# A change to a kernel

A Trainium2 kernel in raw Bass. Each change is traced through the code before it is run; then its result is given, and at the end why.

## The inputs

From the reference program:

~~~python
kernel_name = 'mk_macaron_d1_jaxref_r4_07f131'
~~~

The reference program's inputs, by name, type and shape:

~~~text
L0_attn_x: float32 [4, 1024, 256]
L0_attn_ln1_w: float32 [256]
L0_attn_ln2_w: float32 [256]
L0_attn_wq: float32 [256, 256]
L0_attn_wk: float32 [256, 256]
L0_attn_wv: float32 [256, 256]
L0_attn_wo: float32 [256, 256]
L0_attn_wi: float32 [256, 16]
L0_attn_bi: float32 [16]
L0_attn_wf: float32 [256, 16]
L0_attn_bf: float32 [16]
L0_attn_w_gate: float32 [256, 704]
L0_attn_w_up: float32 [256, 704]
L0_attn_w_down: float32 [704, 256]
L0_ffn_gate_W: float32 [8, 256]
L0_ffn_gate_b: float32 [8]
L0_ffn_wi_W: float32 [1024, 256]
L0_ffn_wi_b: float32 [1024]
L0_ffn_wo_W: float32 [256, 1024]
L0_ffn_wo_b: float32 [256]
L0_ffn_lora_A: float32 [8, 4, 256]
L0_ffn_lora_B: float32 [8, 1024, 4]
~~~

## The kernel

This version passes the check below. Parts that the changes do not touch are left out, as marked.

~~~python
import numpy as np
import concourse.bass as bass
import concourse.mybir as mybir
from concourse.alu_op_type import AluOpType as ALU
P = 128
N_SEQ, SEQ, D = 4, 1024, 256
TILES = 4
BLOCK = TILES * P
BLOCKS = N_SEQ * SEQ // BLOCK
DC = D // P
F = 1024
FT = F // P
E, R = 8, 4
ER = E * R
GW = E + ER
H, HD = 16, 16
HV = HD + 1
HH = P // HD
I = 704
IT = -(-I // P)
KI = D + 2 * H
QUAD = 4
NQ = H // QUAD
SLOTS = 6
STACK = SLOTS * HD
LS = 3 * ER
LS2 = LS + 2
F32, F32R, BF16 = mybir.dt.float32, mybir.dt.float32r, mybir.dt.bfloat16
ACT = mybir.ActivationFunctionType
AX_X = mybir.AxisListType.X
class Signal:
    def __init__(self, sem, per, step=1):
        self.sem, self.per, self.step = sem, per, step
    def at(self, run, count):
# ... lines 35 to 57 stand in the diff
        if steps:
            yield steps
def build(nc, a, out):
    from contextlib import ExitStack
    ctx = ExitStack()
    with ctx:
        def sb(name, shape, dt=F32):
            return ctx.enter_context(nc.sbuf_tensor(name, shape, dt))
        def sig(name, per=1, step=1):
            return Signal(ctx.enter_context(nc.semaphore(name)), per, step)
# ... lines 68 to 77 left out
        wo_h, wo_l = pair("wo", [P, FT, D])
# ... lines 79 to 89 left out
        ln2 = sb("ln2", [P, DC])
        x_in = sb("x_in", [P, TILES, D])
        x_mid = sb("x_mid", [P, TILES, D])
        x_out = sb("x_out", [P, TILES, D])
# ... lines 94 to 98 left out
        xT = sb("xT", [P, DC, BLOCK])
        xT_h, xT_l = pair("xT", [P, DC, BLOCK])
# ... lines 101 to 107 left out
        u_st = sb("u_st", [P, BLOCK], F32R)
        narrow = sb("narrow", [P, BLOCK])
        fT = narrow[0:H].rearrange("h (j t) -> h j t", j=TILES)
        fTz = narrow[32:32 + H].rearrange("h (j t) -> h j t", j=TILES)
        u_hi = narrow[2 * ER:LS]
        r_h = sb("r_h", [P, 2, BLOCK], F32R)
        r_l = sb("r_l", [P, 2, BLOCK], F32R)
        a_st = sb("a_st", [P, TILES, 6])
# ... lines 116 to 118 left out
        xc = sb("xc", [P, TILES, D])
        hn = sb("hn", [P, TILES, D])
        hT_h, hT_l = pair("hT", [P, DC, BLOCK])
        q32 = sb("q32", [P, DC, BLOCK])
        pa = sb("pa", [P, DC, BLOCK], BF16)
        pb = sb("pb", [P, DC, BLOCK], BF16)
        pc = sb("pc", [P, DC, BLOCK], BF16)
# ... lines 126 to 131 left out
        decay = sb("decay", [P, TILES * H + DC * TILES])
        dm = sb("dm", [P, NQ, QUAD * P])
        arena = sb("arena", [P, 2, H * BLOCK // 4])
# ... lines 135 to 143 left out
        yT_h, yT_l = pair("yT", [P, DC, P])
        th, gm = pt[:, 0], pt[:, 1]
        m_h = sb("m_h", [P, 2, BLOCK], F32R)
        m_l = sb("m_l", [P, 2, BLOCK], F32R)
        wo_b = y[:, 0]
        psum = [ctx.enter_context(nc.psum_tensor(f"bank{n}", [P, 512], F32)) for n in range(8)]
        T, U, A = psum[0:2], psum[2:4], psum[4:8]
        parts_d = nc.dram_tensor("parts_scratch", (2, 3, H, HD, BLOCK), BF16).ap()
        f_d = nc.dram_tensor("f_scratch", (TILES, NQ, QUAD * P), F32).ap()
        s_const = sig("const_loaded", 1, 16)
        s_early = [sig(f"early_loaded{n}", 1, 16) for n in range(5)]
        s_early_hi, s_early_lo = sig("early_hi"), sig("early_lo")
        s_late = [sig(f"late_loaded{n}", 1, 16) for n in range(2)]
        s_late_scaled, s_late_hi, s_late_lo = sig("late_scaled"), sig("late_hi"), sig("late_lo")
        s_setup = sig("setup_done")
        n_setup = 7
        s_xin = sig("x_loaded", 1, 16)
        s_xout = sig("x_stored", 1, 16)
        f_stats, f_mean, f_var = sig("f_stats", TILES), sig("f_mean", 6), sig("f_var")
        f_rstd, f_xn, f_xb = sig("f_rstd"), sig("f_xn", TILES), sig("f_xb")
        f_tr, f_x32, f_xh, f_xl = sig("f_tr", DC), sig("f_x32", DC), sig("f_xh", DC), sig("f_xl", DC)
        f_route, f_sel, f_u = sig("f_route"), sig("f_sel", 6), sig("f_u", 3)
        f_uT, f_uh, f_ul = sig("f_uT"), sig("f_uh", 2), sig("f_ul")
        f_up, f_rh, f_rl, f_dn, f_y = sig("f_up", FT), sig("f_rh", FT), sig("f_rl", FT), sig("f_dn", FT), sig("f_y", TILES)
        a_stats, a_mean, a_small = sig("a_stats", 2 * TILES), sig("a_mean", 11), sig("a_small", 7)
        a_pow = sig("a_pow", 3)
        a_z, a_h, a_xc, a_xx = sig("a_z", TILES), sig("a_h", 2 * TILES), sig("a_xc"), sig("a_xx")
        a_tr, a_hh, a_hl = sig("a_tr", 2 * DC), sig("a_hh", 2 * DC), sig("a_hl", 2 * DC)
        a_q, a_q32 = sig("a_q", DC), sig("a_q32", DC)
        a_pa, a_r1, a_pb, a_pc = sig("a_pa", 2 * DC), sig("a_r1", 2 * DC), sig("a_pb", 2 * DC), sig("a_pc", 2 * DC)
        a_kv, a_k32, a_g, a_clip = sig("a_kv", 2 * TILES), sig("a_k32", TILES), sig("a_g", TILES), sig("a_clip", TILES)
        a_i, a_tf, a_v, a_f = sig("a_i", TILES), sig("a_tf", TILES), sig("a_v", TILES), sig("a_f", TILES)
        a_kT, a_fT, a_fTs, a_cum = sig("a_kT", DC), sig("a_fT"), sig("a_fTs", 2), sig("a_cum", TILES)
# ... lines 177 to 183 stand in the diff
        a_state, a_cm, a_cb = sig("a_state", TILES), sig("a_cm", TILES), sig("a_cb", 2 * TILES + 2)
        a_yT, a_yh, a_yl, a_wo, a_x2 = (sig(n, TILES) for n in ("a_yT", "a_yh", "a_yl", "a_wo", "a_x2"))
        a_gu, a_th, a_m1, a_m, a_mh, a_ml, a_md = sig("a_gu", 2 * IT), sig("a_th", IT), sig("a_m1", IT), sig("a_m", IT), sig("a_mh", IT), sig("a_ml", IT), sig("a_md", IT)
        a_x3 = sig("a_x3", TILES)
        woT = a["wo"].rearrange("(c p) n -> p c n", p=P)
        half_ft = FT // 2
        early = [(z, a["wi"][0:P], wi_h[:, 0], wi_l[:, 0]), (xc, a["wi"][P:D], wi_h[:, 1], wi_l[:, 1]),
                 (x_mid, a["lora"], lora_b[0:LS2], None),
# ... lines 192 to 194 left out
        wgu_in = [(a["wgu"][c * P:(c + 1) * P].unsqueeze(1), wgu_h[:, c:c + 1], wgu_l[:, c:c + 1], ln2[:, c:c + 1], 1.0)
# ... lines 196 to 206 left out
        consts = [(ident[:], a["ident"]), (ident4[:], a["ident4"]), (headmask[:], a["headmask"]),
# ... lines 208 to 211 left out
                  (gate_bias[:], a["gate_bias"].partition_broadcast(P)),
                  (ln1[:], a["ln1"]), (ln2[:], a["ln2"])]
        def flat(ap):
            return ap.rearrange("p a b -> p (a b)") if len(ap.shape) == 3 else ap
        def held(engine, value):
            return value if isinstance(value, int) else engine.snap(value)
        def ffn1_run(b):
# ... lines 219 to 231 stand in the diff
            play(first, None, None, 0, None)
            first = None
            play(1, None, 0, 1, 2)
            with engine.Fori(2, BLOCKS) as t:
                play(t, t * 2 - 2, t - 1, t * 2 - 1, t * 2)
            play(BLOCKS, 2 * BLOCKS - 2, BLOCKS - 1, None, 2 * BLOCKS - 1)
            play(BLOCKS + 1, 2 * BLOCKS - 1, None, None, None)
        block = ctx.enter_context(nc.Block())
        @block.sync
        def _(sp):
            def load_x(b):
                sp.dma_start(x_in[:], a["x"][bass.ds(b, 1)].rearrange("a j p d -> p (a j) d")).then_inc(s_xin.sem, 16)
            sp.dma_start(x_in[:], a["x"][0].rearrange("j p d -> p j d")).then_inc(s_xin.sem, 16)
            for n, (stage, src, hi, lo) in enumerate(early):
                dst = stage[0:hi.shape[0]]
                if len(src.shape) == 2:
                    dst = flat(dst)
                sp.dma_start(dst, src).then_inc(s_early[n].sem, 16)
                if n == 0:
                    for to, of in consts:
                        sp.dma_start(to, of).then_inc(s_const.sem, 16)
            for n, (src, hi, lo, _, _) in enumerate(late):
                sp.wait_ge(s_late_lo.sem, s_late_lo.at(0, n - 1))
                sp.dma_start(late_stage(n), src).then_inc(s_late[n % 2].sem, 16)
            def load(run, b, first, k):
                if isinstance(b, int) and b == 0:
                    return
                value = held(sp, f_y.at(ffn1_run(b - 1), TILES))
                sp.wait_ge(s_const.sem, s_const.at(len(consts), 0))
                sp.wait_ge(f_y.sem, value)
                load_x(b)
            def fin(run, b, first, k):
                if not first:
                    value = held(sp, f_y.at(run, TILES))
                    sp.wait_ge(s_const.sem, s_const.at(len(consts), 0))
                    sp.wait_ge(f_y.sem, value)
                    sp.dma_start(out[bass.ds(b, 1)].rearrange("a j p d -> p (a j) d"), x_out[:]).then_inc(s_xout.sem, 16)
            def store_parts(b, u):
                for n, (sem, part) in enumerate(((a_pa, pa), (a_pb, pb), (a_pc, pc))):
                    sp.wait_ge(sem.sem, sem.at(b, DC * (u + 1)))
                    for m in range(DC):
                        sp.dma_start(parts_d[u, n, m * HH:(m + 1) * HH].rearrange("h e t -> (h e) t"), part[:, m]
# ... lines 274 to 293 stand in the diff
                sp.wait_ge(s_const.sem, s_const.at(len(consts), 0))
                sp.wait_ge(d_f.sem, value)
                sp.wait_ge(a_P.sem, a_P.at(b, u - NQ + 1))
                sp.wait_ge(a_wv.sem, a_wv.at(b, u - NQ + 1))
                sp.dma_start(dm[:, g], f_d[j, g].partition_broadcast(P)).then_inc(d_fb[g].sem, 16)
            def fT_(b, k):
                store_parts(b, 1)
                sp.wait_ge(a_fTs.sem, a_fTs.at(b, 1))
                for g in range(NQ):
                    sp.wait_ge(d_fb[g].sem, d_fb[g].at(b - 1, TILES))
                for g in range(NQ):
                    sp.dma_start(f_d[:, g].rearrange("j (h t) -> h j t", h=QUAD), fTz[QUAD * g:QUAD * (g + 1)]).then_inc(d_f.sem, 16)
                for u in range(NQ):
                    load_f(b, u)
            def mix(b, u):
                if u + NQ < TILES * NQ:
                    load_f(b, u + NQ)
            schedule(sp, {"f_load": load, "f_fin": fin, "a_q": q, "a_fT": fT_, "a_stack": load_stack, "a_mix": mix})
            sp.wait_ge(s_xout.sem, s_xout.at(BLOCKS, 0))
        @block.gpsimd
        def _(pool):
            nc.gpsimd.memset(minus_half[:], -0.5).then_inc(s_setup.sem, 1)
            def split_late():
# ... lines 317 to 319 left out
                for n, (src, hi, lo, factors, const) in enumerate(late):
                    s = late_stage(n)
                    pool.wait_ge(s_late[n % 2].sem, s_late[n % 2].at(n // 2 + 1, 0))
                    if factors is not None:
                        for c in range(hi.shape[1]):
                            nc.gpsimd.tensor_scalar(s[:, c], s[:, c], factors[:, c:c + 1], 1.0, ALU.mult, ALU.mult
                                                    ).then_inc(s_late_scaled.sem, 1)
                        scaled += hi.shape[1]
                    elif const != 1.0:
                        nc.gpsimd.tensor_scalar(s, s, const, 1.0, ALU.mult, ALU.mult).then_inc(s_late_scaled.sem, 1)
                        scaled += 1
                    pool.wait_ge(s_late_scaled.sem, s_late_scaled.at(scaled, 0))
# ... lines 332 to 342 stand in the diff
                nc.gpsimd.tensor_tensor(x[:], x[:], bias, ALU.add).then_inc(f_xb.sem, 1)
            def tr(run, b, first, k):
                pool.wait_ge(f_route.sem, f_route.at(run - 1, 1))
                for c in range(DC):
                    pool.wait_ge(f_xh.sem, f_xh.at(run, c + 1))
# ... lines 348 to 360 stand in the diff
                    pool.wait_ge(a_pb.sem, a_pb.at(b, n + 1))
                    nc.gpsimd.tensor_tensor(pc[:, m], r1[:, m], pb[:, m], ALU.subtract).then_inc(a_pc.sem, 1)
            def mix(b, u):
                j, g = divmod(u, NQ)
                pool.wait_ge(a_D.sem, a_D.at(b, u + 1))
                if j:
                    pool.wait_ge(a_state.sem, a_state.at(b, j))
                else:
                    pool.wait_ge(a_state.sem, a_state.at(b - 1, TILES))
                w = dm[:, g].rearrange("p (h t) -> p h t", h=QUAD)[:, :, P - 1:P].to_broadcast([P, QUAD, HV])
                heads = slice(QUAD * g, QUAD * (g + 1))
                pool.wait_ge(a_v.sem, a_v.at(b, j + 1))
                nc.gpsimd.tensor_tensor(wv[:, heads], vp[:, j, heads], w, ALU.mult).then_inc(a_wv.sem, 1)
            def aln2(b, k):
# ... lines 375 to 380 stand in the diff
                pool.wait_ge(a_mh.sem, a_mh.at(b, i + 1))
                if i > 1:
# ... lines 383 to 389 stand in the diff
            act.wait_ge(s_const.sem, s_const.at(len(consts), 0))
            nc.scalar.mul(half_wo_b[:], wo_b, 0.5).then_inc(s_setup.sem, 1)
            for n, (stage, src, hi, lo) in enumerate(early):
                act.wait_ge(s_early[n].sem, s_early[n].at(1, 0))
                nc.scalar.copy(flat(hi), flat(stage[0:hi.shape[0]])).then_inc(s_early_hi.sem, 1)
                if lo is None:
                    act.wait_ge(s_early_lo.sem, s_early_lo.at(n + 1, 0))
                    nc.scalar.copy(hi[LS:LS + 1], flat(stage[LS:LS + 1])).then_inc(s_early_hi.sem, 1)
            def tr(run, b, first, k):
                for c in range(DC):
                    act.wait_ge(f_tr.sem, f_tr.at(run, c + 1))
                    act.wait_ge(f_up.sem, f_up.at(run - 1, FT))
                    nc.scalar.copy(xT_h[:, c], T[c][:]).then_inc(f_xh.sem, 1)
            def lora(run, b, first, k):
                act.wait_ge(f_uT.sem, f_uT.at(run, 1))
                nc.scalar.copy(u_st[0:2 * ER], T[1][0:2 * ER]).then_inc(f_uh.sem, 1)
                act.wait_ge(f_ul.sem, f_ul.at(run - 1, 1))
                nc.scalar.copy(u_hi.bitcast(F32R), T[1][2 * ER:LS]).then_inc(f_uh.sem, 1)
            def relu(run, b, first, f):
                act.wait_ge(f_up.sem, f_up.at(run, f + 1))
                act.wait_ge(f_dn.sem, f_dn.at(run, f - 1))
                nc.scalar.activation(r_h[:, f % 2], U[f % 2][:], ACT.Relu).then_inc(f_rh.sem, 1)
            def atr(b, k):
                for c in range(DC):
# ... lines 414 to 419 stand in the diff
                    act.wait_ge(a_kv.sem, a_kv.at(b, 2 * TILES))
                    nc.scalar.copy(hT_h[:, c], A[c][:]).then_inc(a_hh.sem, 1)
            def q(b, m):
                act.wait_ge(a_q.sem, a_q.at(b, m + 1))
                act.wait_ge(a_oi.sem, a_oi.at(b - 1, TILES))
                nc.scalar.copy(q32[:, m], A[2 + m][:]).then_inc(a_q32.sem, 1)
                act.wait_ge(d_parts.sem, d_parts.at(b - 1, 6 * DC))
                nc.scalar.copy(pa[:, m], A[2 + m][:]).then_inc(a_pa.sem, 1)
                second_part(b, m)
            def second_part(b, n):
                act.wait_ge(a_r1.sem, a_r1.at(b, n + 1))
                nc.scalar.copy(pb[:, n % DC], r1[:, n % DC]).then_inc(a_pb.sem, 1)
            def kv(b, j):
                act.wait_ge(a_kv.sem, a_kv.at(b, 2 * j + 1))
                act.wait_ge(a_state.sem, a_state.at(b - 1, TILES))
                nc.scalar.copy(k32[:, j], A[0][:, 0:D]).then_inc(a_k32.sem, 1)
                act.wait_ge(a_clip.sem, a_clip.at(b, j + 1))
                act.wait_ge(a_wv.sem, a_wv.at(b - 1, TILES * NQ))
                act.wait_ge(a_O.sem, a_O.at(b - 1, TILES * NQ))
                nc.scalar.activation(vp[:, j, :, HD], g32[:, j, 0:H], ACT.Exp).then_inc(a_i.sem, 1)
                nc.scalar.activation(fg[:, j], g32[:, j, H:2 * H], ACT.Tanh, scale=0.5).then_inc(a_tf.sem, 1)
            def kT(b, k):
                act.wait_ge(d_parts.sem, d_parts.at(b, 3 * DC))
                for m in range(DC):
                    act.wait_ge(a_kT.sem, a_kT.at(b, m + 1))
                    nc.scalar.copy(pa[:, m], A[2 + m][:]).then_inc(a_pa.sem, 1)
                for m in range(DC):
                    second_part(b, DC + m)
            def fT_(b, k):
                act.wait_ge(a_fT.sem, a_fT.at(b, 1))
                act.wait_ge(d_f.sem, d_f.at(b - 1, NQ))
                src = A[0][0:H].rearrange("h (j t) -> h j t", j=TILES)
                nc.scalar.copy(fTz[:, :, 1:P], src[:, :, 1:P]).then_inc(a_fTs.sem, 1)
                nc.scalar.copy(fT[:], src).then_inc(a_fTs.sem, 1)
            def dec(b, k):
                act.wait_ge(a_dT.sem, a_dT.at(b, 1))
                act.wait_ge(a_cb.sem, a_cb.at(b, 0))
                nc.scalar.copy(decay[:], A[1][:, 0:TILES * H + DC * TILES]).then_inc(a_dec.sem, 1)
            def yT_(b, j):
# ... lines 459 to 462 left out
                    act.wait_ge(a_wo.sem, a_wo.at(b - 1, TILES))
                nc.scalar.copy(flat(yT_h[:]), A[0][:, 0:D]).then_inc(a_yh.sem, 1)
            def gu(b, i):
                rows = P if i < IT - 1 else last_rows
                act.wait_ge(a_gu.sem, a_gu.at(b, 2 * i + 1))
                nc.scalar.activation(th[:rows], A[2][:rows], ACT.Tanh, scale=0.5).then_inc(a_th.sem, 1)
                act.wait_ge(a_m.sem, a_m.at(b, i + 1))
# ... lines 470 to 476 stand in the diff
            v = nc.vector
            v.memset(cb[:], 0.0).then_inc(s_setup.sem, 1)
            v.memset(keep[:], 1.0).then_inc(s_setup.sem, 1)
            v.memset(zeros[:], 0.0).then_inc(s_setup.sem, 1)
            v.memset(fTz[:], 0.0).then_inc(s_setup.sem, 1)
            v.memset(u_st[LS:P].bitcast(F32), 1.0).then_inc(s_setup.sem, 1)
            def split_early():
                count = 0
                for n, (stage, src, hi, lo) in enumerate(early):
                    s = flat(stage[0:hi.shape[0]])
                    dve.wait_ge(s_early[n].sem, s_early[n].at(1, 0))
                    dve.wait_ge(s_early_hi.sem, s_early_hi.at(n + 1 + (n > 2), 0))
                    if lo is not None:
# ... lines 490 to 494 left out
            def moments(st, mv, done, run, before, eps):
                means, squares = (st[:, :, 1], st[:, :, 4]), (st[:, :, 2], st[:, :, 5])
                v.tensor_tensor(mv[:, 0], *means, ALU.add).then_inc(done.sem, 1)
                v.tensor_tensor(mv[:, 1], *means, ALU.subtract).then_inc(done.sem, 1)
                v.tensor_tensor(mv[:, 2], *squares, ALU.add).then_inc(done.sem, 1)
                dve.wait_ge(done.sem, done.at(run, before + 1))
                v.tensor_scalar(mv[:, 3], mv[:, 0], 0.5, None, ALU.mult).then_inc(done.sem, 1)
                dve.wait_ge(done.sem, done.at(run, before + 2))
                v.tensor_tensor(mv[:, 4], mv[:, 1], mv[:, 1], ALU.mult).then_inc(done.sem, 1)
# ... lines 504 to 510 stand in the diff
                else:
                    dve.wait_ge(a_x3.sem, a_x3.at(b, TILES))
                    x = x_out
                for j in range(TILES):
                    v.bn_stats(f_st[:, j], x[:, j]).then_inc(f_stats.sem, 1)
# ... lines 516 to 521 stand in the diff
                    v.tensor_scalar(xn[:, j], x[:, j], f_mv[:, 3, j:j + 1], f_rs[:, j:j + 1], ALU.subtract, ALU.mult
                                    ).then_inc(f_xn.sem, 1)
            def tr(run, b, first, k):
                for c in range(DC):
                    dve.wait_ge(f_xh.sem, f_xh.at(run, c + 1))
                    v.tensor_tensor(xT_l[:, c], T[c][:], xT_h[:, c].bitcast(F32), ALU.subtract).then_inc(f_xl.sem, 1)
            def gate(run, b, first, k):
                dve.wait_ge(f_route.sem, f_route.at(run, 1))
# ... lines 530 to 549 left out
            def lora(run, b, first, k):
                dve.wait_ge(f_uh.sem, f_uh.at(run, 2))
                v.tensor_tensor(u_st[2 * ER:LS], T[1][2 * ER:LS], u_hi, ALU.subtract).then_inc(f_ul.sem, 1)
            def relu(run, b, first, f):
# ... lines 554 to 556 left out
                                       ).then_inc(f_rl.sem, 1)
            def fin(run, b, first, k):
                dve.wait_ge(f_dn.sem, f_dn.at(run, FT))
                dve.wait_ge(f_xb.sem, f_xb.at(run, 1))
                if first:
                    dve.wait_ge(a_xc.sem, a_xc.at(b - 1, 1))
                x, to = (x_in, x_mid) if first else (x_out, x_out)
# ... lines 564 to 581 stand in the diff
                                    ).then_inc(a_z.sem, 1)
                dve.wait_ge(a_small.sem, a_small.at(b, 4))
# ... lines 584 to 589 stand in the diff
                    dve.wait_ge(a_z.sem, a_z.at(b, j + 1))
                    v.tensor_scalar(hn[:, j], z[:, j], a_sm[:, 2, j:j + 1], None, ALU.mult).then_inc(a_h.sem, 1)
            def atr(b, k, n=0):
                for c in range(DC):
                    dve.wait_ge(a_hh.sem, a_hh.at(b, n + c + 1))
                    v.tensor_tensor(hT_l[:, c], A[c][:], hT_h[:, c].bitcast(F32), ALU.subtract).then_inc(a_hl.sem, 1)
            def q(b, m):
# ... lines 597 to 599 left out
            def kv(b, j):
# ... lines 601 to 606 left out
                dve.wait_ge(a_kv.sem, a_kv.at(b, 2 * j + 2))
                v.tensor_tensor(vp[:, j, :, 0:HD], A[1][:, 0:D].rearrange("p (h d) -> p h d", h=H),
                                vp[:, j, :, HD:HV].to_broadcast([P, H, HD]), ALU.mult).then_inc(a_v.sem, 1)
                dve.wait_ge(a_tf.sem, a_tf.at(b, j + 1))
                v.tensor_scalar(fg[:, j], fg[:, j], 0.5, 0.5, ALU.mult, ALU.add).then_inc(a_f.sem, 1)
            def kT(b, k):
# ... lines 613 to 616 left out
            def fT_(b, k):
                dve.wait_ge(a_fTs.sem, a_fTs.at(b, 2))
                dve.wait_ge(a_dT.sem, a_dT.at(b, 0))
                for j in range(TILES):
                    v.tensor_tensor_scan(cumT[:, j], fT[:, j], zeros[:], 1.0, ALU.mult, ALU.add).then_inc(a_cum.sem, 1)
            def scan(b, u):
                j, g = divmod(u, NQ)
                dve.wait_ge(d_fb[g].sem, d_fb[g].at(b, j + 1))
                v.tensor_tensor_scan(dm[:, g], dm[:, g], ident4[:], 0.0, ALU.mult, ALU.add).then_inc(a_D.sem, 1)
            def score(b, u):
                g = u % NQ
                dve.wait_ge(a_D.sem, a_D.at(b, u + 1))
                dve.wait_ge(a_S.sem, a_S.at(b, u + 1))
# ... lines 630 to 632 left out
            def carry(b, j):
                dve.wait_ge(a_oi.sem, a_oi.at(b, j + 1))
                cum = decay[:, j * H:(j + 1) * H].unsqueeze(2).to_broadcast([P, H, HV])
                v.tensor_tensor(o1[:], heads(A[1]), cum, ALU.mult).then_inc(a_t1.sem, 1)
            def sum_(b, j):
                dve.wait_ge(a_t1.sem, a_t1.at(b, j + 1))
                dve.wait_ge(a_O.sem, a_O.at(b, NQ * (j + 1)))
                v.tensor_tensor(o1[:], heads(A[0]), o1[:], ALU.add).then_inc(a_o.sem, 1)
                dve.wait_ge(a_o.sem, a_o.at(b, j + 1))
                v.tensor_scalar(den[:, 0], o1[:, :, HD], 1.0, None, ALU.max).then_inc(a_den.sem, 1)
                dve.wait_ge(a_den.sem, a_den.at(b, 3 * j + 1))
                v.scalar_tensor_tensor(den[:, 1], o1[:, :, HD], -1.0, den[:, 0], ALU.mult, ALU.max).then_inc(a_den.sem, 1)
# ... lines 645 to 651 left out
                v.tensor_tensor(y[:, j % 2].rearrange("p (h d) -> p h d", h=H), o1[:, :, 0:HD],
                                den[:, 2].unsqueeze(2).to_broadcast([P, H, HD]), ALU.mult).then_inc(a_y.sem, 1)
            def state(b, j):
# ... lines 655 to 657 left out
                for m in range(DC):
                    last = TILES * H + m * TILES + j
                    v.scalar_tensor_tensor(cb[:, m], cb[:, m], decay[:, last:last + 1], cm[:, m], ALU.mult, ALU.add
                                           ).then_inc(a_cb.sem, 1)
                dve.wait_ge(a_cb.sem, a_cb.at(b, 2 * j + 2))
                if j == TILES - 1:
                    v.tensor_scalar(flat(cb[:]), flat(cb[:]), keep[:, 0:1], None, ALU.mult).then_inc(a_cb.sem, 1)
                    v.tensor_scalar(keep[:], keep[:], -1.0, 1.0, ALU.mult, ALU.add).then_inc(a_cb.sem, 1)
            def yT_(b, j):
                dve.wait_ge(a_yh.sem, a_yh.at(b, j + 1))
                v.tensor_tensor(flat(yT_l[:]), A[0][:, 0:D], flat(yT_h[:]).bitcast(F32), ALU.subtract).then_inc(a_yl.sem, 1)
# ... lines 669 to 678 stand in the diff
                v.tensor_tensor(a_mv[:, 1], odd, odd, ALU.mult).then_inc(a_mean.sem, 1)
                v.tensor_tensor(a_mv[:, 2], a_st[:, :, 2], a_st[:, :, 5], ALU.add).then_inc(a_mean.sem, 1)
                dve.wait_ge(a_mean.sem, a_mean.at(b, 8))
                v.tensor_tensor(a_mv[:, 3], a_mv[:, 0], a_mv[:, 1], ALU.add).then_inc(a_mean.sem, 1)
                dve.wait_ge(a_mean.sem, a_mean.at(b, 9))
                v.tensor_scalar(a_mv[:, 5], a_mv[:, 2], 1.0 / D, 1e-6, ALU.mult, ALU.add).then_inc(a_mean.sem, 1)
                dve.wait_ge(a_mean.sem, a_mean.at(b, 11))
                v.scalar_tensor_tensor(a_sm[:, 3], a_mv[:, 3], 0.5, a_mv[:, 5], ALU.mult, ALU.add).then_inc(a_small.sem, 1)
                dve.wait_ge(a_pow.sem, a_pow.at(b, 3))
                dve.wait_ge(a_tr.sem, a_tr.at(b, DC))
# ... lines 689 to 691 left out
            def gu(b, i):
# ... lines 693 to 698 left out
                v.tensor_tensor(gm[:rows], A[3][:rows], gm[:rows], ALU.mult).then_inc(a_m.sem, 1)
            def mfin(b, k):
                dve.wait_ge(a_md.sem, a_md.at(b, IT))
                dve.wait_ge(a_xx.sem, a_xx.at(b, 1))
                dve.wait_ge(s_xout.sem, s_xout.at(b, 0))
                for j in range(TILES):
                    v.tensor_tensor(x_out[:, j], A[j // 2][:, (j % 2) * D:(j % 2 + 1) * D], xc[:, j], ALU.add
# ... lines 706 to 713 stand in the diff
        @block.tensor
        def _(pe):
            def product(dst, left, right, first=True, last=True, **more):
                (lh, ll), (rh, rl) = left, right
                nc.tensor.matmul(dst, lh, rh, start=first, stop=False, **more)
                yield
                nc.tensor.matmul(dst, ll, rh, start=False, stop=False, **more)
                yield
                return nc.tensor.matmul(dst, lh, rl, start=False, stop=last, **more)
            def tiles(j):
                return slice((j % 2) * D, (j % 2 + 1) * D)
            def tr(run, b, first, k):
                pe.wait_ge(f_y.sem, f_y.at(run - 1, TILES))
                for c in range(DC):
                    for j in range(TILES):
                        pe.wait_ge(f_xn.sem, f_xn.at(run, j + 1))
                        done = nc.tensor.transpose(T[c][:, j * P:(j + 1) * P], xn[:, j, c * P:(c + 1) * P], ident[:])
                        if j == TILES - 1:
                            done.then_inc(f_tr.sem, 1)
                        yield
            def gate(run, b, first, k):
# ... lines 735 to 742 left out
            def up(run, b, first, f):
# ... lines 744 to 747 left out
                cols = slice(f * P, (f + 1) * P)
# ... lines 749 to 752 left out
            def lora(run, b, first, k):
# ... lines 754 to 760 left out
            def act_(run, b, first, f):
# ... lines 762 to 766 left out
            def down(run, b, first, f):
# ... lines 768 to 771 left out
                for j in range(TILES):
                    t = slice(j * P, (j + 1) * P)
# ... lines 774 to 778 left out
            def atr(b, k, n=0):
                if n:
                    pe.wait_ge(a_x2.sem, a_x2.at(b, TILES))
                    pe.wait_ge(a_cb.sem, a_cb.at(b, 2 * TILES))
                else:
                    pe.wait_ge(a_x3.sem, a_x3.at(b - 1, TILES))
                for c in range(DC):
                    for j in range(TILES):
                        pe.wait_ge(a_h.sem, a_h.at(b, TILES * (2 if n else 1)))
                        done = nc.tensor.transpose(A[c][:, j * P:(j + 1) * P], hn[:, j, c * P:(c + 1) * P], ident[:])
                        if j == TILES - 1:
                            done.then_inc(a_tr.sem, 1)
                        yield
            def q(b, m):
# ... lines 793 to 795 left out
                cols = slice(m * P, (m + 1) * P)
                for c in range(DC):
# ... lines 798 to 800 left out
                    if c == DC - 1:
                        done.then_inc(a_q.sem, 1)
                    yield
            def kv(b, j):
                pe.wait_ge(a_g.sem, a_g.at(b, j))
                t = slice(j * P, (j + 1) * P)
                for n, (lo_col, hi_col) in enumerate(((0, KI), (KI, KI + D))):
# ... lines 808 to 810 left out
                    for c in range(DC):
                        done = yield from product(A[n][:, 0:hi_col - lo_col], (hT_h[:, c, t], hT_l[:, c, t]),
                                                  (wkv_h[:, c, lo_col:hi_col], wkv_l[:, c, lo_col:hi_col]), c == 0, c == DC - 1)
                        if c == DC - 1:
                            done.then_inc(a_kv.sem, 1)
                        yield
            def kT(b, k):
                pe.wait_ge(a_k32.sem, a_k32.at(b, TILES))
                for m in range(DC):
                    pe.wait_ge(a_r1.sem, a_r1.at(b, m + 1))
                    for j in range(TILES):
                        done = nc.tensor.transpose(A[2 + m][:, j * P:(j + 1) * P], k32[:, j, m * P:(m + 1) * P], ident[:])
                        if j == TILES - 1:
                            done.then_inc(a_kT.sem, 1)
                        yield
            def fT_(b, k):
                pe.wait_ge(a_f.sem, a_f.at(b, TILES))
                pe.wait_ge(a_g.sem, a_g.at(b, TILES))
                for j in range(TILES):
                    done = nc.tensor.transpose(A[0][0:H, j * P:(j + 1) * P], fg[:, j], ident[:])
                    if j == TILES - 1:
                        done.then_inc(a_fT.sem, 1)
                    yield
            def dec(b, k):
# ... lines 835 to 839 left out
                    nc.tensor.transpose(A[1][:, j * H:(j + 1) * H], cumT[:, j], ident[0:H, 0:H])
                    yield
                for m in range(DC):
                    at = TILES * H + m * TILES
                    done = nc.tensor.matmul(A[1][:, at:at + TILES], headsel[:, m], cumT[:, :, P - 1], start=True, stop=True)
                    if m == DC - 1:
                        done.then_inc(a_dT.sem, 1)
# ... lines 847 to 853 stand in the diff
                    pe.wait_ge(a_P.sem, a_P.at(b, u - 1))
                t = slice((j % 2) * P, (j % 2 + 1) * P)
                for n in range(QUAD):
                    h = QUAD * g + n
                    done = nc.tensor.matmul(A[2 + u % 2][:, n * P:(n + 1) * P], ks[:, h, t], qs[:, h, t], start=True, stop=True)
                    if n == QUAD - 1:
                        done.then_inc(a_S.sem, 1)
                    yield
            def mix(b, u):
                j, g = divmod(u, NQ)
# ... lines 864 to 866 left out
                elif g == 0:
                    pe.wait_ge(a_x2.sem, a_x2.at(b, j))
# ... lines 869 to 875 left out
            def carry(b, j):
# ... lines 877 to 879 left out
                t = slice(j * P, (j + 1) * P)
# ... lines 881 to 885 left out
            def state(b, j):
                pe.wait_ge(a_t1.sem, a_t1.at(b, j + 1))
                pe.wait_ge(a_wv.sem, a_wv.at(b, NQ * (j + 1)))
# ... lines 889 to 902 left out
            def wo(b, j):
# ... lines 904 to 909 left out
            def gu(b, i):
# ... lines 911 to 913 left out
                else:
                    pe.wait_ge(a_P.sem, a_P.at(b, TILES * NQ))
                for n in range(2):
                    cols = slice(n * I + i * P, n * I + i * P + rows)
# ... lines 918 to 924 left out
            def mdown(b, i):
                rows = P if i < IT - 1 else last_rows
                pe.wait_ge(a_ml.sem, a_ml.at(b, i + 1))
                for j in range(TILES):
                    t = slice(j * P, (j + 1) * P)
# ... lines 930 to 937 left out
            schedule(pe, {"f_tr": tr, "f_gate": gate, "f_up": up, "f_lora": lora, "f_act": act_, "f_down": down,
                          "a_tr": atr, "a_q": q, "a_kv": kv, "a_kT": kT, "a_fT": fT_, "a_decay": dec, "a_score": score,
                          "a_mix": mix, "a_carry": carry, "a_state": state, "a_yT": yT_, "a_wo": wo,
                          "a_tr2": lambda b, k: atr(b, k, DC), "a_gu": gu, "a_mdown": mdown})
def kernel(**inputs):
# ... lines 943 to 945 left out
    att = lambda name: g["L0_attn_" + name]
    ffn = lambda name: g["L0_ffn_" + name]
    cat = np.concatenate
    lora = ffn("lora_B").transpose(0, 2, 1).reshape(ER, F)
    bias = ffn("wi_b")[None]
    head = np.arange(P) // HD
    arrays = {
        "x": att("x").reshape(BLOCKS, TILES, P, D),
        "wi": ffn("wi_W").T, "wo": ffn("wo_W").T,
        "lora": cat([lora, lora, lora, bias, bias]),
        "wq": att("wq"), "wkv": cat([att("wk"), att("wi"), att("wf"), att("wv")], axis=1), "wao": att("wo"),
        "wgu": cat([att("w_gate"), att("w_up")], axis=1), "wd": att("w_down"),
        "route_w": cat([ffn("gate_W"), ffn("lora_A").reshape(ER, D)]).T,
        "route_b": ffn("gate_b"), "wo_b": ffn("wo_b"), "gate_bias": cat([att("bi"), att("bf")]),
        "ln1": att("ln1_w").reshape(DC, P).T, "ln2": att("ln2_w").reshape(DC, P).T,
        "ident": np.eye(P, dtype=np.float32), "ident4": np.tile(np.eye(P, dtype=np.float32), (1, QUAD)),
        "headmask": np.tile(np.repeat(head[:, None] == np.arange(HH), HV, axis=1), (1, DC)).astype(np.float32),
        "headsel": np.stack([np.arange(H)[:, None] == head + m * HH for m in range(DC)], axis=1).astype(np.float32),
# ... lines 964 to 972 left out
~~~

## The check

Each version is built for the chip and then run in the instruction-level simulator with its race detector on. The run must end, and the outputs must be finite and agree with the reference within bounds. A version can fail by a data race, a semaphore race, a deadlock, NaN or inf, wrong values, a read of memory that it has not written, or a refusal by the build. The simulator fills memory that was never written with NaN and refuses most reads of bytes that still belong to an earlier tile. The race detector takes semaphore waits and drains, with what follows from them, as order. Queue order serves between TensorE's matmuls and transposes, except in the row-tile case below; on another engine it does not order a compute instruction's write after an earlier compute instruction's read, whatever the distance. It also counts as data races, when nothing orders them, two engines on one PSUM bank and 32-partition quadrant, reads included; two matmuls from different row tiles of one tiling mode into one bank and quadrant; and two Pool instructions in which different Q7 cores both read or both write the same 16 partitions, the cores being counted from each operand's start partition. A wait on an engine's compute instruction covers its earlier compute instructions. Most reads of SBUF or PSUM bytes last written under another tensor's name are refused, padding included.

## Change 1, to the kernel above

~~~diff
--- before.py
+++ after.py
@@ -35,23 +35,23 @@
         value = (run * self.per + count) * self.step
         return max(value, 0) if isinstance(value, int) else value
 def iteration(ffn2, att, ffn1, ffn2_next):
-    present = {"2": ffn2, "a": att, "1": ffn1, "n": ffn2_next}
+    present = {"2": ffn2, "a": att, "1": ffn1, "n": ffn2_next, "m": ffn1}
     order = """
-        1 load; 2 tr; 2 up 0; 2 up 1 & 2 gate; a ln; 2 lora; 2 act 0; 2 up 2; 2 act 1; 2 down 0; 2 up 3; 2 act 2; a tr; 2 down 1;
-        2 up 4; 2 act 3; a q 0; 2 down 2; a q 1; 2 act 4; a kv 0; 2 down 3; 2 up 5; a kv 1; 2 act 5; 2 down 4; a kv 2;
-        2 up 6; a kv 3; 2 act 6; 2 down 5; a kT; a fT; 2 up 7; a decay; 2 act 7; a stack 0; 1 ln; 2 down 6; a scan 0; a scan 1;
-        2 down 7; 2 fin; 1 tr; a scan 2; a scan 3; a carry 0; 1 up 0; a score 0; a score 1; 1 up 1 & 1 gate;
-        a mix 0 & 1 lora; a score 2; 1 act 0; a mix 1 & 1 up 2; a score 3; a mix 2 & 1 act 1; a mix 3 & 1 down 0; a scan 4; a state 0;
-        a sum 0; a scan 5; a score 4; a score 5; 1 up 3; a yT 0; a carry 1; 1 act 2; 1 down 1;
-        a wo 0; a scan 6; 1 up 4;
-        a mix 4 & 1 act 3; a score 6; a scan 7; a mix 5 & 1 down 2; a score 7; a stack 1; a mix 6; a mix 7; a state 1; a sum 1;
-        a scan 8; a scan 9; a score 8; a score 9; 1 up 5; a yT 1; a carry 2; 1 act 4; 1 down 3; a wo 1;
-        a scan 10; a mix 8; a score 10; a scan 11; a mix 9 & 1 down 4; a score 11; a mix 10; a mix 11; a state 2; a sum 2;
-        a scan 12; a scan 13; a score 12; a score 13; 1 up 6; a yT 2; a carry 3; 1 act 5; 1 down 5; a wo 2;
-        a mix 12; a scan 14; a score 14; a mix 13 & 1 up 7; a scan 15; a score 15; a mix 14 & 1 act 6; a mix 15; a state 3; a sum 3;
-        1 down 6; a yT 3; 1 act 7; a wo 3; a ln2; 1 down 7; 1 fin; a tr2;
-        a gu 0; a gu 1; a mdown 0; a gu 2; a mdown 1; a gu 3; a mdown 2; a gu 4; a mdown 3; a gu 5; a mdown 4;
-        a mdown 5; a mfin; n ln"""
+        a tr; 2 normal; a q 0; a copy; a q 1; a kv 0; 2 tr; a kv 1; 2 up 0; a kv 2; 2 up 1 & 2 gate; a kv 3; a kT; a fT; 2 lora;
+        2 act 0; 2 act 1; 2 up 2; a decay; 2 down 0; 2 act 2; 2 up 3; 2 down 1; 2 act 3; a stack 0; 2 down 2; a scan 0; a scan 1;
+        2 up 4; a scan 2; a scan 3; a carry 0; a score 0; 2 act 4; a score 1;
+        a mix 0 & 2 down 3; a score 2; a mix 1 & 2 up 5; 2 act 5; a score 3; a stack 2; a mix 2 & 2 down 4; a scan 4;
+        a mix 3 & 2 up 6; 2 act 6; a sum 0; a state 0; a score 4; 2 down 5; a yT 0; a scan 5; a score 5; 2 up 7; 2 act 7; a wo 0;
+        a carry 1; a scan 6; 1 load; 1 stats; 2 down 6; 1 normal;
+        a mix 4 & 2 down 7; 2 fin; a score 6; a scan 7; a mix 5; a score 7; a stack 3; a mix 6 & 1 tr; a scan 8; a mix 7;
+        a sum 1; a state 1; a score 8; 1 up 0; a yT 1; a scan 9; a score 9; 1 up 1 & 1 gate; a wo 1; a carry 2; a scan 10;
+        a mix 8 & 1 lora; a score 10; 1 act 0; 1 act 1; a scan 11; a mix 9; a score 11; a mix 10 & 1 down 0; a scan 12;
+        a mix 11 & 1 up 2; 1 act 2; a sum 2; a state 2; a score 12; 1 down 1; a yT 2; a scan 13; a score 13; 1 up 3; 1 act 3; a wo 2;
+        a carry 3; a scan 14; a mix 12 & 1 down 2; a score 14; a mix 13 & 1 up 4; 1 act 4; a scan 15; a score 15;
+        a mix 14 & 1 down 3; a mix 15 & 1 up 5; 1 act 5; a sum 3; a state 3; 1 down 4; a yT 3; 1 up 6; 1 act 6; a wo 3; a ln2;
+        1 down 5; 1 up 7; 1 act 7; 1 down 6; a tr2; 1 down 7; 1 fin;
+        a gu 0; a gu 1; m stats; a mdown 0; a gu 2; m z; a mdown 1; a gu 3; m normal; a mdown 2; a gu 4; a mdown 3; a gu 5; a mdown 4;
+        a mdown 5; a mfin; n stats"""
     for group in order.split(";"):
         steps = [step.split() for step in group.split("&")]
         steps = [(stage, name, int(k[0]) if k else 0) for stage, name, *k in steps if present[stage]]
@@ -177,7 +177,7 @@
         a_dT, a_dec = sig("a_dT"), sig("a_dec")
         d_parts = sig("d_parts", 2 * 3 * DC, 16)
         d_f = sig("d_f", NQ, 16)
-        d_stack = sig("d_stack", 2 * 2 * SLOTS, 16)
+        d_stack = sig("d_stack", 3 * 2 * SLOTS, 16)
         d_fb = [sig(f"d_fb{n}", TILES, 16) for n in range(NQ)]
         a_D, a_S, a_P, a_wv, a_O = (sig(n, TILES * NQ) for n in ("a_D", "a_S", "a_P", "a_wv", "a_O"))
         a_oi, a_t1, a_o, a_den, a_y = sig("a_oi", TILES), sig("a_t1", TILES), sig("a_o", TILES), sig("a_den", 3 * TILES), sig("a_y", TILES)
@@ -219,13 +219,13 @@
             return 0 if isinstance(b, int) and b == 0 else b * 2 - 1
         def schedule(engine, steps):
             def play(t, run2, att, run1, run_next):
-                runs = {"1": (run1, t, True), "2": (run2, t - 2, False), "n": (run_next, t - 1, False), "a": (att,)}
+                runs = {"1": (run1, t, True), "2": (run2, t - 2, False), "n": (run_next, t - 1, False), "a": (att,), "m": (t,)}
                 for group in iteration(run2 is not None, att is not None, run1 is not None, run_next is not None):
-                    named = [(steps.get(("a_" if stage == "a" else "f_") + name), stage, k) for stage, name, k in group]
+                    named = [(steps.get(("a_" if stage in "am" else "f_") + name), stage, k) for stage, name, k in group]
                     running = [step(*runs[stage], k) for step, stage, k in named if step]
                     while running:
                         running = [step for step in running if step is not None and next(step, ended) is not ended]
-                    if t is first and group[0][1] == "ln" and "setup" in steps:
+                    if t is first and group[0][:2] == ("1", "normal") and "setup" in steps:
                         steps["setup"]()
             ended = object()
             first = 0
@@ -274,20 +274,22 @@
                                      ).then_inc(d_parts.sem, 16)
             def q(b, m):
                 if m == DC - 1:
-                    sp.wait_ge(d_stack.sem, d_stack.at(b - 1, 2 * 2 * SLOTS))
+                    sp.wait_ge(d_stack.sem, d_stack.at(b - 1, 3 * 2 * SLOTS))
                     store_parts(b, 0)
-            def load_stack(b, half):
+            def load_stack(b, j):
                 value = held(sp, d_parts.at(b, 2 * 3 * DC))
                 sp.wait_ge(s_const.sem, s_const.at(len(consts), 0))
                 sp.wait_ge(d_parts.sem, value)
-                if half:
-                    sp.wait_ge(a_S.sem, a_S.at(b, TILES * NQ // 2))
+                if j:
+                    sp.wait_ge(a_S.sem, a_S.at(b, (j - 1) * NQ))
                 else:
                     sp.wait_ge(a_S.sem, a_S.at(b - 1, TILES * NQ))
+                tokens = slice(j * P, (j + 1 if j else 2) * P)
+                to = slice(j % 2 * P, (j % 2 + 1 if j else 2) * P)
                 for u, (dst, order) in enumerate(((qs, (0, 0, 1, 1, 0, 2)), (ks, (0, 1, 0, 1, 2, 0)))):
                     for slot, n in enumerate(order):
-                        src = parts_d[u, n, :, :, half * (BLOCK // 2):(half + 1) * (BLOCK // 2)]
-                        sp.dma_start(dst[slot * HD:(slot + 1) * HD], src.rearrange("h e t -> e h t")).then_inc(d_stack.sem, 16)
+                        sp.dma_start(dst[slot * HD:(slot + 1) * HD, :, to],
+                                     parts_d[u, n, :, :, tokens].rearrange("h e t -> e h t")).then_inc(d_stack.sem, 16)
             def load_f(b, u):
                 j, g = divmod(u, NQ)
                 value = held(sp, d_f.at(b, NQ))
@@ -332,11 +334,12 @@
                     nc.gpsimd.tensor_copy(hi[:], s).then_inc(s_late_hi.sem, 1)
                     pool.wait_ge(s_late_hi.sem, s_late_hi.at(n + 1, 0))
                     nc.gpsimd.tensor_tensor(lo[:], s, hi[:].bitcast(F32), ALU.subtract).then_inc(s_late_lo.sem, 1)
-            def ln(run, b, first, k):
+            def stats(run, b, first, k):
                 if isinstance(run, int) and run == 0:
                     pool.wait_ge(s_setup.sem, s_setup.at(n_setup, 0))
                 pool.wait_ge(f_var.sem, f_var.at(run, 1))
                 nc.gpsimd.tensor_tensor(f_rs[:], f_ve[:], minus_half[:], ALU.pow).then_inc(f_rstd.sem, 1)
+            def normal(run, b, first, k):
                 pool.wait_ge(f_xn.sem, f_xn.at(run, TILES))
                 x = x_in if first else x_out
                 bias = half_wo_b[:].unsqueeze(1).to_broadcast([P, TILES, D])
@@ -348,13 +351,12 @@
                     pool.wait_ge(f_xl.sem, f_xl.at(run, c + 1))
                     nc.gpsimd.tensor_tensor(xT[:, c], xT_h[:, c].bitcast(F32), xT_l[:, c].bitcast(F32), ALU.add
                                             ).then_inc(f_x32.sem, 1)
-            def aln(b, k):
-                pool.wait_ge(a_x3.sem, a_x3.at(b - 1, TILES))
+            def astats(b, k):
                 pool.wait_ge(a_small.sem, a_small.at(b, 1))
                 nc.gpsimd.tensor_tensor(a_sm[:, 1], a_sm[:, 0], minus_half[:], ALU.pow).then_inc(a_pow.sem, 1)
+            def az(b, k):
                 pool.wait_ge(a_small.sem, a_small.at(b, 6))
                 nc.gpsimd.tensor_tensor(a_sm[:, 2], a_sm[:, 0], minus_half[:], ALU.pow).then_inc(a_pow.sem, 1)
-                nc.gpsimd.tensor_copy(xc[:], x_mid[:]).then_inc(a_xc.sem, 1)
             def split(b, u):
                 for m in range(DC):
                     n = DC * u + m
@@ -375,6 +377,7 @@
                 pool.wait_ge(a_x2.sem, a_x2.at(b, TILES))
                 pool.wait_ge(a_small.sem, a_small.at(b, 7))
                 nc.gpsimd.tensor_tensor(a_sm[:, 4], a_sm[:, 3], minus_half[:], ALU.pow).then_inc(a_pow.sem, 1)
+                pool.wait_ge(a_xc.sem, a_xc.at(b, 1))
                 nc.gpsimd.tensor_tensor(xc[:], xc[:], z[:], ALU.add).then_inc(a_xx.sem, 1)
             def gu(b, i):
                 rows = P if i < IT - 1 else last_rows
@@ -383,7 +386,7 @@
                     pool.wait_ge(a_md.sem, a_md.at(b, i - 1))
                 nc.gpsimd.tensor_tensor(m_l[:rows, i % 2], gm[:rows], m_h[:rows, i % 2].bitcast(F32), ALU.subtract
                                         ).then_inc(a_ml.sem, 1)
-            schedule(pool, {"setup": split_late, "f_ln": ln, "f_tr": tr, "a_ln": aln, "a_q": lambda b, m: split(b, 0) if m else None,
+            schedule(pool, {"setup": split_late, "f_stats": stats, "f_normal": normal, "f_tr": tr, "a_stats": astats, "a_z": az, "a_q": lambda b, m: split(b, 0) if m else None,
                             "a_kT": lambda b, k: split(b, 1), "a_mix": mix, "a_ln2": aln2, "a_gu": gu})
         @block.scalar
         def _(act):
@@ -414,6 +417,10 @@
                     act.wait_ge(a_tr.sem, a_tr.at(b, c + 1))
                     act.wait_ge(a_gu.sem, a_gu.at(b - 1, 2 * IT))
                     nc.scalar.copy(hT_h[:, c], A[c][:]).then_inc(a_hh.sem, 1)
+            def acopy(b, k):
+                act.wait_ge(a_x3.sem, a_x3.at(b - 1, TILES))
+                act.wait_ge(f_y.sem, f_y.at(ffn1_run(b), TILES))
+                nc.scalar.copy(xc[:], x_mid[:]).then_inc(a_xc.sem, 1)
             def atr2(b, k):
                 for c in range(DC):
                     act.wait_ge(a_tr.sem, a_tr.at(b, DC + c + 1))
@@ -470,7 +477,7 @@
                 if i > 1:
                     act.wait_ge(a_md.sem, a_md.at(b, i - 1))
                 nc.scalar.copy(m_h[:rows, i % 2], gm[:rows]).then_inc(a_mh.sem, 1)
-            schedule(act, {"f_tr": tr, "f_lora": lora, "f_act": relu, "a_tr": atr, "a_q": q, "a_kv": kv, "a_kT": kT,
+            schedule(act, {"f_tr": tr, "a_copy": acopy, "f_lora": lora, "f_act": relu, "a_tr": atr, "a_q": q, "a_kv": kv, "a_kT": kT,
                            "a_fT": fT_, "a_decay": dec, "a_yT": yT_, "a_tr2": atr2, "a_gu": gu})
         @block.vector
         def _(dve):
@@ -504,7 +511,7 @@
                 dve.wait_ge(done.sem, done.at(run, before + 3))
                 v.tensor_scalar(mv[:, 5], mv[:, 2], 1.0 / D, eps, ALU.mult, ALU.add).then_inc(done.sem, 1)
                 dve.wait_ge(done.sem, done.at(run, before + 6))
-            def ln(run, b, first, k):
+            def stats(run, b, first, k):
                 if first:
                     dve.wait_ge(s_xin.sem, s_xin.at(b, 1))
                     x = x_in
@@ -516,6 +523,8 @@
                 dve.wait_ge(f_stats.sem, f_stats.at(run, TILES))
                 moments(f_st, f_mv, f_mean, run, 0, 1e-5)
                 v.scalar_tensor_tensor(f_ve[:], f_mv[:, 4], 0.25, f_mv[:, 5], ALU.mult, ALU.add).then_inc(f_var.sem, 1)
+            def normal(run, b, first, k):
+                x = x_in if first else x_out
                 dve.wait_ge(f_rstd.sem, f_rstd.at(run, 1))
                 dve.wait_ge(f_tr.sem, f_tr.at(run - 1, DC))
                 for j in range(TILES):
@@ -564,18 +573,19 @@
                 for j in range(TILES):
                     v.scalar_tensor_tensor(to[:, j], T[j // 2][:, (j % 2) * D:(j % 2 + 1) * D], 0.5, x[:, j],
                                            ALU.mult, ALU.add).then_inc(f_y.sem, 1)
-            def aln(b, k):
+            def astats(b, k):
                 dve.wait_ge(f_y.sem, f_y.at(ffn1_run(b), TILES))
                 for j in range(TILES):
                     v.bn_stats(a_st[:, j], x_mid[:, j]).then_inc(a_stats.sem, 1)
                 dve.wait_ge(a_stats.sem, a_stats.at(b, TILES))
                 moments(a_st, a_mv, a_mean, b, 0, 1e-5)
                 v.scalar_tensor_tensor(a_sm[:, 0], a_mv[:, 4], 0.25, a_mv[:, 5], ALU.mult, ALU.add).then_inc(a_small.sem, 1)
-                dve.wait_ge(a_pow.sem, a_pow.at(b, 1))
-                dve.wait_ge(a_xx.sem, a_xx.at(b - 1, 1))
                 v.tensor_scalar(a_sm[:, 5], a_mv[:, 2], 1.0 / D, None, ALU.mult).then_inc(a_small.sem, 1)
                 dve.wait_ge(a_small.sem, a_small.at(b, 2))
                 v.scalar_tensor_tensor(a_sm[:, 5], a_mv[:, 4], 0.25, a_sm[:, 5], ALU.mult, ALU.add).then_inc(a_small.sem, 1)
+            def az(b, k):
+                dve.wait_ge(a_pow.sem, a_pow.at(b, 1))
+                dve.wait_ge(a_xx.sem, a_xx.at(b - 1, 1))
                 v.tensor_tensor(a_sm[:, 3], a_sm[:, 1], a_sm[:, 1], ALU.mult).then_inc(a_small.sem, 1)
                 for j in range(TILES):
                     v.tensor_scalar(z[:, j], x_mid[:, j], a_mv[:, 3, j:j + 1], a_sm[:, 1, j:j + 1], ALU.subtract, ALU.mult
@@ -584,6 +594,7 @@
                 v.tensor_tensor(a_sm[:, 3], a_sm[:, 3], a_sm[:, 5], ALU.mult).then_inc(a_small.sem, 1)
                 dve.wait_ge(a_small.sem, a_small.at(b, 5))
                 v.tensor_scalar(a_sm[:, 0], a_sm[:, 3], 1e-6, None, ALU.add).then_inc(a_small.sem, 1)
+            def anormal(b, k):
                 dve.wait_ge(a_pow.sem, a_pow.at(b, 2))
                 dve.wait_ge(a_tr.sem, a_tr.at(b, 0))
                 for j in range(TILES):
@@ -669,10 +680,9 @@
             def wo(b, j):
                 dve.wait_ge(a_wo.sem, a_wo.at(b, j + 1))
                 v.tensor_tensor(z[:, j], A[0][:, D:2 * D], z[:, j], ALU.add).then_inc(a_x2.sem, 1)
+                dve.wait_ge(a_x2.sem, a_x2.at(b, j + 1))
+                v.bn_stats(a_st[:, j], z[:, j]).then_inc(a_stats.sem, 1)
             def aln2(b, k):
-                for j in range(TILES):
-                    dve.wait_ge(a_x2.sem, a_x2.at(b, j + 1))
-                    v.bn_stats(a_st[:, j], z[:, j]).then_inc(a_stats.sem, 1)
                 dve.wait_ge(a_stats.sem, a_stats.at(b, 2 * TILES))
                 even, odd = a_st[:, :, 1], a_st[:, :, 4]
                 v.tensor_tensor(a_mv[:, 0], even, even, ALU.mult).then_inc(a_mean.sem, 1)
@@ -706,8 +716,8 @@
                                     ).then_inc(a_x3.sem, 1)
             dve.wait_ge(s_setup.sem, s_setup.at(n_setup, 0))
             dve.wait_ge(s_const.sem, s_const.at(len(consts), 0))
-            schedule(dve, {"setup": split_early, "f_ln": ln, "f_tr": tr, "f_gate": gate, "f_lora": lora, "f_act": relu,
-                           "f_fin": fin, "a_ln": aln, "a_tr": atr, "a_q": q, "a_kv": kv, "a_kT": kT, "a_fT": fT_,
+            schedule(dve, {"setup": split_early, "f_stats": stats, "f_normal": normal, "f_tr": tr, "f_gate": gate, "f_lora": lora,
+                           "f_act": relu, "f_fin": fin, "a_stats": astats, "a_z": az, "a_normal": anormal, "a_tr": atr, "a_q": q, "a_kv": kv, "a_kT": kT, "a_fT": fT_,
                            "a_scan": scan, "a_score": score, "a_carry": carry, "a_sum": sum_, "a_state": state, "a_yT": yT_,
                            "a_wo": wo, "a_ln2": aln2,
                            "a_tr2": lambda b, k: atr(b, k, DC), "a_gu": gu, "a_mfin": mfin})
@@ -847,7 +857,7 @@
                     yield
             def score(b, u):
                 j, g = divmod(u, NQ)
-                pe.wait_ge(d_stack.sem, d_stack.at(b, 2 * SLOTS * (j // 2 + 1)))
+                pe.wait_ge(d_stack.sem, d_stack.at(b, 2 * SLOTS * max(j, 1)))
                 if u < 2:
                     pe.wait_ge(a_r1.sem, a_r1.at(b, 2 * DC))
                 else:
~~~

### Trace

1. Hunks in diff order.
 - `iteration`: new order, stage `m` keyed on `ffn1`, `ln` split into `stats`/`normal`/`z`, and `a stack 0, 2, 3` in place of `0, 1`.
 - `d_stack`: 24 becomes 36 increments per block.
 - `schedule`: `m` maps to `a_` steps with run `(t,)`, and setup follows `("1","normal")`.
 - SP: `load_stack(b, j)` writes column slots of `qs`/`ks`.
 - Pool: `stats`/`normal`, `astats`/`az`; the `xc` copy is removed and an `a_xc` wait added.
 - ACT: `acopy` writes `xc` from `x_mid`.
 - DVE: `stats`/`normal`, `astats`/`az`/`anormal`; `bn_stats` of `z` moves into `wo`.
 - PE: `score` waits on `d_stack` at `2 * SLOTS * max(j, 1)`.

2. Run numbers. At t=0 only `1` and `m` exist: run 0, then `m` for block 0. At t=1, att is 0, run1 is 1, `m` is block 1 and `n stats` is run 2. At t=2, `2 normal` gets run 2, `1 stats` run 3, `n stats` run 4. At t=BLOCKS, run1 is None, so `m` is absent; `n stats` and the last `2 normal` both have run 2*BLOCKS-1. `ffn1_run(t)` gives 0, 1, 3, ..., the run just finished by `1 fin`. Every `a_` count stays in block order.

3. Setup. In block 0, does `group[0][:2] == ("1", "normal")` match? The group elements are tuples and `t is first` holds with 0, so it does. Pool `stats` produces `f_rstd` before `normal` waits for `f_xn`, so setup is reached on both engines. The early `m z` writes `z`, which was an early stage. DVE has already run `split_early`, waiting on `s_early_hi`, and `az` waits on `a_pow`, which Pool issues after `split_late`. That also covers the late stages, since Pool waited for each late load.

4. Do the split FFN buffers survive? `f_mv` and `f_rs` are read in `2 normal`; `1 stats` rewrites `f_mv`. Between them DVE `tr` waits `f_xh`, which follows `f_tr`, which follows PE's wait for `f_xn`. `f_rs` is rewritten by Pool only after `f_var` of the new run, and that DVE instruction comes after the old `normal`. Both close. The FFN1 order `act 0; act 1; down 0; up 2; act 2` satisfies `f_dn.at(run, f - 1)`: act 2 needs one down, act 3 two, act 5 four (down 0 to 3), act 7 six. FFN2 matches.

5. Attention norms. `a_small`: `astats` gives 1, 2, 3; `az` 4, 5, 6; `aln2` 7. `az` waits for 4 before reading column 5, which covers increment 3. `m stats` of block t follows `a ln2` of t-1, so no count is overtaken. `a_st` in `wo`: the block's moments reads were waited at mean 6, and each `bn_stats` waits `a_x2` for its own `z[:, j]`. `az` writes `z` after `a_xx.at(b - 1, 1)`; DVE's own earlier read of `z` is covered through `a_h`, PE's `a_tr`, `a_hh` and the DVE `tr2` step. `hn` is rewritten after `a_tr.at(b, 0)`, all transposes of b-1.

6. `xc` on ACT. The copy waits `a_x3.at(b - 1, TILES)` (the old `mfin` reads) and `f_y.at(ffn1_run(b), TILES)` (the `x_mid` data). The next `fin` waits `a_xc.at(b - 1, 1)` before rewriting `x_mid`. Pool now waits `a_xc` before its in-place add. The ScalarE copy is SBUF to SBUF and legal.

7. `load_stack` geometry. j=0: tokens 0:256 to columns 0:256. j=2: tokens 256:384 to 0:128. j=3: tokens 384:512 to 128:256. `score` reads slot j%2. Overwriting slot 0 waits `a_S` 4 (tile 0 done); slot 1 waits `a_S` 8 (tile 1 done). Old reads are safe.

8. Can SP block for ever? `stack 2` waits for scores 0 to 3, whose `dm` loads were issued in `fT_`. `stack 3` waits for scores 4 to 7; their `load_f` calls come in `mix 0` to `mix 3`, before it. No cycle appears there.

9. Does the count on `d_stack` still name particular DMAs? Take block 0, in units of 16. Stack 0 raises it 0 to 12. Scores 0 to 7 wait for `12 * max(j, 1)` = 12. Stack 2 is issued at `a_S` 4; score 0 waited for 12, so stack 0 has landed. Stack 3 is issued at `a_S` 8; scores 4 to 7 (j=1) again waited for only 12. So nothing in `a_S` 8 says that stack 2 has landed.

10. Could another SP wait between `stack 2` and `stack 3` supply it? `load_f` waits `d_f`, `s_const`, `a_P` and `a_wv`; `load` waits `s_const` and `f_y`; `fin` likewise. `load_stack(3)` waits `d_parts`, `s_const` and `a_S`. `a_P` and `a_wv` for u up to 7 rest on scores and scans of tiles 0 and 1. None of them names `d_stack`. The only wait for 24 is in `score` with j=2, and score 8 comes after `a stack 3` in the order, with no edge back to SP before stack 3 issues.

11. Consequence. If nothing else shows that stack 2 has landed, up to 24 DMAs (stacks 2 and 3) can be in flight on one semaphore when PE waits for 24, that is 384. Then eleven DMAs of stack 2 plus one of stack 3 would meet it, or partial engine increments from both. The Trainium skill (DMA: Bandwidth & Descriptors) says completion is not FIFO per issuing engine, and that two DMAs in flight sharing a semaphore can pass a threshold before the earlier one has landed. All being on the SP queue does not by itself order their increments.

12. Was this present before? Half 1 waited for `a_S` 8, whose scores had waited for 12, so half 0 was complete before half 1 was issued. The old chain closed every batch through `a_S`; the new split into three loses that link between batches 2 and 3. The j=3 wait for 36 covers all, and the next block's stack 0 waits for 16 scores, so only the 24 threshold is in question. The same gap would leave score 8's matmul reads of `qs`/`ks` unordered with stack 2's writes, if nothing else covers them.

13. Remaining places. PE and DVE bodies for `state`, `carry` and `mix` are partly left out, so bank order there is not judged. The printed `sum_` waits `a_t1` and `a_O` by count, so swapping `sum` and `state` breaks nothing visible. The added `d_stack` counts in `q` (36 of b-1) agree with 3 batches of 12.

14. Weighing. One fault looks likely: the wait for 24 on `d_stack` may be met by increments of two different batches. It would be an ambiguous semaphore wait first, with a data race on `qs`/`ks` as its result. The forecast is a semaphore race at tile 2's first score; a plain data race report is the second possibility.

Verdict before the run: it fails with a semaphore race (chance of passing: 8 in 100).

### Result

The version passed the check.

## Why change 1 passed

A near version failed with a data race:

~~~text
RaceCondition: Single-core race (core 0)
READ(arena) without proper synchronization with prior op WRITE(arena) which is Pool instruction #35, but this READ is only synchronized with Pool instructions through #33.
Prior Instruction I-724 :  PL TensorScalarPtr wait:S[late_loaded0]>=16 out=[dt.float32@arena_set:[[4096, 128], [1, 256]]] in=[dt.float32@arena_set:[[4096, 128], [1, 256]], dt.float32@ln1_set:[[2, 128], [1, 1]], 1] op0=AluOpType.mult reverse0=False op1=AluOpType.mult reverse1=False apply_transpose=False is_tensor_scalar_addr=False is_scalar_tensor_tensor=False is_tensor_tensor_scan=False negate_second_output=False  update:S[late_scaled]++1
[cut]
~~~

From that version to this one:

~~~diff
--- before.py
+++ after.py
@@ -226,5 +226,5 @@
                     while running:
                         running = [step for step in running if step is not None and next(step, ended) is not ended]
-                    if t is first and group[0][1] == "normal" and "setup" in steps:
+                    if t is first and group[0][:2] == ("1", "normal") and "setup" in steps:
                         steps["setup"]()
             ended = object()
~~~

The place most easily broken is the one-time setup. At t=0 the stages `1` and `m` are both present, and both hold a step called `normal`. The passing line `group[0][:2] == ("1", "normal")` fires once.

The near version's `group[0][1] == "normal"` matches `m normal` too, so `split_late` runs a second time on Pool. Its local `scaled` counts from the start again, but `late_scaled` keeps its old value. Waits such as `s_late_scaled.at(scaled, 0)` are therefore already met and no longer order the new `tensor_scalar` before the read of the stage. The message fits: I-724 scales `arena` with `ln1` and raises `late_scaled`, and a later read is synchronized only through Pool #33, not #35. The reader is cut off; likely it is the Pool `tensor_copy` to `hi` in the repeated run. Before the change the test matched the single `1 ln`, since `a ln` and `n ln` are absent at t=0.

The rule comes from the code and the message: a wait on a count already reached by earlier increments does not order a later instruction that raises the same semaphore.

The run reported nothing on `d_stack`. The dm load that SP issues in `mix 2`, behind stack 2, is waited for by DVE's `scan 6`, and SP learns of that before stack 3 through `a_wv` or `f_y`; the run does not say what made the detector accept it.

The trace in hindsight. Step 3 asked only whether `("1", "normal")` matches at t=0. It never asked whether it matches once, nor why the stage letter is tested beside the name. With `"m": ffn1` in `present`, `m normal` plays at t=0, and `scaled` restarts per call; that shows the real risk and the line closing it. Step 3 was right that `z` is an early stage: the printed `early` list begins with `(z, a["wi"][0:P], ...)`.

Steps 9 to 12 count the DMAs correctly: 12, 24 and 36, with stack 3 gated on 8 scores that waited for 12. The false step is 10, which missed the dm load behind stack 2 that `scan 6` waits for; step 14 made this a near-certain report. The run contradicts the forecast, though it does not show why the detector stayed silent. The passing version still waits nowhere for 24 on `d_stack` before it issues stack 3. The DMA page says completion is not FIFO per issuing engine and warns of two DMAs in flight sharing a semaphore. No chip was run, and the simulator pass does not settle what a chip does.

To carry over. When a schedule change reuses a step name under another stage and a one-time hook is keyed on step names, check that the hook fires exactly once; a second call with restarted local counts finds its semaphore waits already met.
